# A change to a kernel

A Trainium2 kernel in raw Bass. Each change is traced through the code before it is run; then its result is given, and at the end why.

## The inputs

The reference program's inputs, by name, type and shape:

~~~text
L0_attn_a_x: float32 [1, 1024, 256]
L0_attn_a_wq: float32 [256, 16, 128]
L0_attn_a_wk: float32 [256, 16, 128]
L0_attn_a_wv: float32 [256, 16, 128]
L0_attn_a_wo: float32 [16, 128, 256]
L0_attn_a_q_scale: float32 [128]
L0_attn_a_k_scale: float32 [128]
L0_attn_b_w_attn: float32 [256, 768]
L0_attn_b_b_attn: float32 [768]
L0_attn_b_w_proj: float32 [256, 256]
L0_attn_b_b_proj: float32 [256]
L0_ffn_gate_w: float32 [16, 256]
L0_ffn_w1: float32 [16, 176, 256]
L0_ffn_w2: float32 [16, 256, 176]
L0_ffn_w3: float32 [16, 176, 256]
L0_ffn_sw1: float32 [352, 256]
L0_ffn_sw2: float32 [256, 352]
L0_ffn_sw3: float32 [352, 256]
~~~

## The kernel

This version passes the check below. Parts that the changes do not touch are left out, as marked.

~~~python
from contextlib import ExitStack
import numpy as np
import concourse.bass as bass
from concourse import mybir
F32 = mybir.dt.float32
F32R = mybir.dt.float32r
BF16 = mybir.dt.bfloat16
I32 = mybir.dt.int32
ALU = mybir.AluOpType
ACT = mybir.ActivationFunctionType
AX = mybir.AxisListType
ds = bass.ds
P = 128
N = 1024
E = 256
NT = N // P
NE = E // P
# ... lines 18 to 23 stand in the diff
LN_EPS = 1e-5
RMS_EPS = 1e-6
MASKED = -1e30
class Chain:
    def __init__(self, eng, sem):
        self.eng, self.sem, self.base, self.n = eng, sem, 0, 0
    def begin(self, base):
        self.base, self.n = base, 0
    def __call__(self, ins):
        ins.then_inc(self.sem, 1)
        self.n += 1
        self.eng.wait_ge(self.sem, self.base + self.n)
def after(eng, sem, value):
    if isinstance(value, int) and value <= 0:
        return
    eng.wait_ge(sem, value)
def own_slot(eng, met):
# ... lines 41 to 50 stand in the diff
    rstd = mk.sb("rstd", [P, NT])
    xn = mk.sb("xn", [P, NT, E]) if xn is None else xn
    xps = [mk.ps(f"xps{u}", [P, 2, 2 * P]) for u in range(NT // 2)]
    x_in = [mk.sem(f"x_in{u}") for u in range(2)]
    half_set = mk.sem("half_set")
    var_ready = mk.sem("var_ready")
    rstd_ready = mk.sem("rstd_ready")
    xn_ready = mk.sem("xn_ready")
    transposed = mk.sem("transposed")
    hi_ready = mk.sem("hi_ready")
    lo_ready = mk.sem("lo_ready")
    chain_sem = mk.sem("chain")
    with nc.Block() as block:
        if load is not None or "sync" in more:
            @block.sync
            def _(sp):
                if load is not None:
                    for u in range(2):
                        sp.dma_start(m.x[:, 4 * u:4 * u + 4, :], load[:, 4 * u:4 * u + 4, :]).then_inc(x_in[u], 16)
# ... lines 70 to 72 left out
        def _(pool):
# ... lines 74 to 76 left out
            nc.gpsimd.tensor_tensor(rstd[:], veps[:], minus_half[:], ALU.pow).then_inc(rstd_ready, 1)
            if "pool" in more:
                more["pool"](pool)
# ... lines 80 to 92 stand in the diff
            for t in range(NT):
                nc.vector.tensor_scalar(xn[:, t, :], m.x[:, t, :], mv[:, t, 0:1], rstd[:, t:t + 1],
                                        ALU.subtract, ALU.mult).then_inc(xn_ready, 1)
            for u in range(NT // 2):
                dve.wait_ge(hi_ready, u + 1)
                cols = slice(2 * P * u, 2 * P * (u + 1))
                nc.vector.tensor_tensor(m.xnt_lo[:, :, cols], xps[u][:, :, :], f32(m.xnt_hi[:, :, cols]),
                                        ALU.subtract).then_inc(lo_ready, 1)
# ... lines 101 to 103 left out
        def _(pe):
            for u in range(NT // 2):
                pe.wait_ge(xn_ready, 2 * u + 2)
                for e in range(NE):
                    for j in range(2):
# ... lines 109 to 114 stand in the diff
                more["scalar_first"](act)
            for u in range(NT // 2):
                act.wait_ge(transposed, u + 1)
                cols = slice(2 * P * u, 2 * P * (u + 1))
                if split_f32:
                    nc.scalar.activation(m.xnt[:, :, cols], xps[u][:, :, :], ACT.Copy)
                nc.scalar.activation(m.xnt_hi[:, :, cols], xps[u][:, :, :], ACT.Copy).then_inc(hi_ready, 1)
            if "scalar" in more:
                more["scalar"](act)
def three(nc, out, w_hi, w_lo, x_hi, x_lo, start, stop, **kw):
# ... lines 125 to 131 stand in the diff
    w_raw = [sb(f"w_raw{i}", [P, NE, C3]) for i in range(2)]
    w_hi = sb("w_hi", [P, NE, C3], F32R)
    w_lo = sb("w_lo", [P, NE, C3], F32R)
    wo_raw = sb("wo_raw", [P, HA, E])
# ... lines 136 to 141 stand in the diff
    w_split = sem("w_split")
    def load_first(sp):
        sp.dma_start(w_raw[0][:, :, :], w_qkv[0]).then_inc(w_in[0], 16)
        sp.dma_start(w_raw[1][:, :, :], w_qkv[1]).then_inc(w_in[1], 16)
# ... lines 146 to 151 stand in the diff
    def first_low(pool):
        pool.wait_ge(first_hi, 1)
        nc.gpsimd.tensor_tensor(w_lo[:, :, :], w_raw[0][:, :, :], f32(w_hi[:, :, :]), ALU.subtract).then_inc(w_split, 1)
    with ExitStack() as inner:
        layer_norm(nc, inner, "ln0", m, load=x,
                   more={"sync": load_first, "scalar_first": first_high, "pool": first_low})
# ... lines 158 to 180 left out
    met = sem("met")
# ... lines 182 to 200 left out
    o_lo_out = sem("o_lo_out")
    op_mm = sem("op_mm")
    op_out = sem("op_out")
# ... lines 204 to 210 stand in the diff
            head(c, c, True)
        with eng.Fori(1, PAIRS - 1) as i:
            for c in range(2):
# ... lines 214 to 216 left out
    def bank_of(p, i):
        return pv_ps if isinstance(p, int) and p == 0 and i % 2 else mm_ps
    with nc.Block() as block:
        @block.sync
# ... lines 221 to 234 stand in the diff
                pool.wait_ge(w_in[c], (h // 2 if isinstance(h, int) else h[0]) * 16 + 16)
                after(pool, qkv_mm, (h if isinstance(h, int) else h[1]) * 8)
                own_slot(pool, met)
                nc.gpsimd.tensor_copy(w_hi[:, :, :], w_raw[c][:, :, :]).then_inc(pool_chain.sem, 1)
                pool_chain.n += 1
                pool.wait_ge(pool_chain.sem, pool_chain.base + pool_chain.n)
                nc.gpsimd.tensor_tensor(w_lo[:, :, :], w_raw[c][:, :, :], f32(w_hi[:, :, :]),
                                        ALU.subtract).then_inc(w_split, 1)
            pool_chain = Chain(pool, half_set)
            def prep_batch(p, b):
                tiles = slice(4 * b, 4 * b + 4)
# ... lines 246 to 250 left out
                qk = qkv[:, tiles, 0:2 * DA].rearrange("p t (c d) -> p t c d", d=DA)
                nc.gpsimd.tensor_tensor(qk, qk, rrms[:, tiles, :].unsqueeze(3).broadcast_to([P, 4, 2, DA]),
                                        ALU.mult).then_inc(qk_scaled, 1)
            def prep_v(p, c):
# ... lines 255 to 261 stand in the diff
            prep_batch(0, 0)
# ... lines 263 to 269 stand in the diff
                own_slot(pool, met)
                nc.gpsimd.tensor_copy(wo_hi[:, :], wo_raw[:, ds(h, 1), :].rearrange("p a e -> p (a e)"))\
                    .then_inc(half_set, 1)
                pool_chain.n += 1
                pool.wait_ge(half_set, pool_chain.base + pool_chain.n)
                own_slot(pool, met)
                nc.gpsimd.tensor_tensor(wo_lo[:, :], wo_raw[:, ds(h, 1), :].rearrange("p a e -> p (a e)"),
                                        f32(wo_hi[:, :]), ALU.subtract).then_inc(wo_split, 1)
# ... lines 278 to 300 left out
        def _(act):
# ... lines 302 to 340 left out
            def head(h, par, prep):
                static = isinstance(h, int)
                for t in range(NT):
# ... lines 344 to 356 left out
                        j = (t // 2 + 2) % 4
                        o_out(h * 4 + (t // 2 - 2), j)
                    if prep and t in (3, 5):
# ... lines 360 to 366 stand in the diff
                qk_out(0, 0, b)
            v_out(0, 0)
            exp_of(0, 0, 0, 0)
# ... lines 370 to 374 left out
        def _(dve):
            chain = Chain(dve, chain_sem)
# ... lines 377 to 384 left out
            def mean_squares(p, b):
                tiles = slice(4 * b, 4 * b + 4)
# ... lines 387 to 454 left out
            base = chain.n
            each_head(dve, head)
            pt_out(8 * HA - 1, NT - 1)
            o_out(4 * HA - 2, 2)
            o_out(4 * HA - 1, 3)
# ... lines 460 to 465 stand in the diff
                if i == 0:
                    pe.wait_ge(w_split, p + 1)
                    after(pe, op_out, (p - 2) * 4)
# ... lines 469 to 473 left out
                for e in range(NE):
                    rows = slice(i * P, (i + 1) * P)
# ... lines 476 to 489 left out
            def scores(g, t, c):
                after(pe, s_exp, g - 1)
                for half in range(2):
                    cols = slice(512 * half, 512 * (half + 1))
                    rows = slice(t * P, (t + 1) * P)
# ... lines 495 to 520 left out
            def project(h, j):
# ... lines 522 to 525 left out
                for k in range(2):
                    rows = slice((2 * j + k) * P, (2 * j + k + 1) * P)
# ... lines 528 to 571 left out
            for j in range(4):
                project(HA - 1, j)
def mixture(nc, scope, tag, m, w13, w2a, w2b, shared, more=(), store=None):
    more = dict(more)
    mk = m.inner(scope, tag)
# ... lines 577 to 584 stand in the diff
            more["sync"](sp)
        for c in range(4):
            es = slice(4 * c, 4 * c + 4)
            sp.dma_start(w13_sb[:, es, :, :], w13[:, es]).then_inc(w_in, 16)
        sp.dma_start(w2_sb[:, :, 0, :], w2a).then_inc(w_in, 16)
        sp.wait_ge(w2_zero, 1)
# ... lines 591 to 633 stand in the diff
    b_ht, b_ht_out, b_y, b_y_out = sem("b_ht"), sem("b_ht_out"), sem("b_y"), sem("b_y_out")
    b_stored = [sem(f"b_stored{i}") for i in range(2)]
    a_mm, b_mm, silu_out, h_out, h_t = sem("a_mm"), sem("b_mm"), sem("silu_out"), sem("h_out"), sem("h_t")
    h_hi_out, h_lo_out, y_mm, y_out = sem("h_hi_out"), sem("h_lo_out"), sem("y_mm"), sem("y_out")
    x_out, stored, chain_sem = sem("x_out"), sem("stored"), sem("chain")
    EARLY = 5
    def bc(ap):
        return ap.unsqueeze(2).broadcast_to(G)
    def steps_of_blocks(eng, step):
        fours = (BLOCKS - 5) // 4
        step(1, 1)
        step(2, 2)
        with eng.Fori(0, fours) as i:
            for k in range(3, 7):
                step(i * 4 + k, k % 4)
        for b in range(3 + 4 * fours, BLOCKS - 2):
            step(b, b % 4)
    with nc.Block() as block:
# ... lines 652 to 677 stand in the diff
                    sp.dma_start(store[:, t, :], m.x[:, t, :]).then_inc(stored, 16)
                sp.wait_ge(stored, 16 * NT)
        @block.gpsimd
        def _(pool):
# ... lines 682 to 712 stand in the diff
                act.wait_ge(a_mm, t + 1)
                after(act, h_out, t - 1)
# ... lines 715 to 717 left out
                nc.scalar.activation(ht_hi[t % 2][:, :, :].rearrange("p a b -> p (a b)"), h_ps[0][:, 0:3 * P],
                                     ACT.Copy).then_inc(h_hi_out, 1)
# ... lines 720 to 723 left out
            def xt_out(b, c):
                c %= 2
                act.wait_ge(b_xt, b + 1)
# ... lines 727 to 747 left out
            def step(b, c):
                silu(b + 1, (c + 1) % 4)
                xt_out(b + 2, (c + 2) % 4)
                y_of(b - 1, (c + 3) % 4)
# ... lines 752 to 758 left out
                shared_tile(t)
        @block.vector
# ... lines 761 to 813 stand in the diff
                dve.wait_ge(b_mm, t + 1)
                after(dve, h_t, t - 1)
                V.tensor_tensor(hidden[q][:, 0:F], gated[q][:, :], u_ps[1][:, 0:F], ALU.mult).then_inc(h_out, 1)
                dve.wait_ge(h_hi_out, t + 1)
                V.tensor_tensor(ht_lo[q][:, :, :].rearrange("p a b -> p (a b)"), h_ps[0][:, 0:3 * P],
                                f32(ht_hi[q][:, :, :]).rearrange("p a b -> p (a b)"),
                                ALU.subtract).then_inc(h_lo_out, 1)
            def shared_add(t):
                dve.wait_ge(y_mm, t + 1)
                V.tensor_tensor(m.x[:, t, :], m.x[:, t, :], y_ps[t % 2][:, 0:E], ALU.add).then_inc(y_out, 1)
# ... lines 824 to 830 left out
            def hid(b, c):
# ... lines 832 to 834 left out
                V.tensor_tensor(hid_b[c][:, 0:INTER], act_b[c], u_ps[c][:, INTER:2 * INTER],
                                ALU.mult).then_inc(b_hid, 1)
            def ht_of(b, c):
                c %= 2
                dve.wait_ge(b_ht, b + 1)
# ... lines 840 to 853 stand in the diff
                if t > EARLY:
                    shared_add(t - 1)
# ... lines 856 to 876 stand in the diff
                W = NT * EXPERTS
                ch = chosen[:, :, :].rearrange("p t e -> p (t e)")
                nc.tensor.matmul(out[:, 0:W], m.before[:, :], ch, start=True, stop=False, skip_group_check=True)
# ... lines 880 to 887 left out
            def shared_up(t):
                rows = slice(t * P, (t + 1) * P)
                if t == EARLY:
                    pe.wait_ge(b_hid, BLOCKS)
# ... lines 892 to 972 left out
            def step(b, c):
                up(b + 1, (c + 1) % 4)
                x_t(b + 2, (c + 2) % 4)
                down(b - 1, (c + 3) % 4)
                h_tr(b, c)
# ... lines 978 to 986 left out
def attention_b(nc, scope, m, w, w_proj, b_proj):
    mk = m.inner(scope, "b")
    S = 6 * DB
    VW = 32
    GH = 4
# ... lines 992 to 1005 left out
        zeros_set, v_set = pk.sem("zeros_set"), pk.sem("v_set")
# ... lines 1007 to 1111 left out
    with ExitStack() as inner:
        ak = m.inner(inner, "ba")
        HALF = NT // 2
# ... lines 1115 to 1118 left out
        rest = ak.sb("rest", [P, HALF, GH])
# ... lines 1120 to 1128 left out
        met, parts_zero, vg_ready = ak.sem("met"), ak.sem("parts_zero"), ak.sem("vg_ready")
# ... lines 1130 to 1190 left out
        with nc.Block() as block:
# ... lines 1192 to 1302 left out
            def _(pe):
# ... lines 1304 to 1343 left out
                def times_v(g, n):
                    j, a, half = n // PIECES, n % PIECES // 2, n % 2
                    c, tiles = slots2[j]
# ... lines 1347 to 1359 left out
                def back(g, c, outs):
# ... lines 1361 to 1394 left out
    with ExitStack() as inner:
# ... lines 1396 to 1398 left out
        w_in, hi_set, w_split = ok.sem("w_in"), ok.sem("hi_set"), ok.sem("w_split")
# ... lines 1400 to 1402 left out
        biased, o_t, hi_out, lo_out, y_mm, y_out = (ok.sem("biased"), ok.sem("o_t"), ok.sem("hi_out"), ok.sem("lo_out"),
                                                    ok.sem("y_mm"), ok.sem("y_out"))
        with nc.Block() as block:
# ... lines 1406 to 1418 left out
            def _(dve):
                dve.wait_ge(w_in, 32)
# ... lines 1421 to 1423 left out
                nc.vector.tensor_tensor(m.x[:, :, :], m.x[:, :, :], bias[:, :].unsqueeze(1).broadcast_to([P, NT, E]),
                                        ALU.add).then_inc(biased, 1)
                for u in range(4):
                    dve.wait_ge(hi_out, u + 1)
                    cols = slice(2 * P * u, 2 * P * (u + 1))
                    nc.vector.tensor_tensor(ot_lo[:, :, cols], o_ps[u][:, :, :], f32(ot_hi[:, :, cols]),
                                            ALU.subtract).then_inc(lo_out, 1)
                dve.wait_ge(biased, 1)
# ... lines 1432 to 1437 stand in the diff
                    for e in range(NE):
                        for j in range(2):
                            last = nc.tensor.transpose(o_ps[u][:, e, j * P:(j + 1) * P],
# ... lines 1441 to 1443 left out
                for t in range(NT):
                    pe.wait_ge(lo_out, t // 2 + 1)
                    after(pe, y_out, t - 1)
                    rows = slice(t * P, (t + 1) * P)
# ... lines 1448 to 1451 left out
class SharedExpert:
    def __init__(self, m):
        self.hi13, self.lo13 = m.sb("s13_hi", [P, NE, 2 * F], F32R), m.sb("s13_lo", [P, NE, 2 * F], F32R)
        self.gate = m.sb("gate", [P, NE, EXPERTS])
        self.hi2, self.lo2 = m.sb("s2_hi", [P, 3, E], F32R), m.sb("s2_lo", [P, 3, E], F32R)
    def steps(self, nc, m, gate, s13, s2a, s2b):
# ... lines 1458 to 1462 left out
        def load(sp):
            for (raw, _, _), src in zip(parts, (s13, s2a, s2b)):
                sp.dma_start(raw, src).then_inc(loaded, 16)
            sp.dma_start(self.gate[:, :, :], gate).then_inc(loaded, 16)
# ... lines 1467 to 1474 left out
class AttentionWeights:
# ... lines 1476 to 1479 left out
    def steps(self, nc, m, ones, w_attn, b_attn, rope):
# ... lines 1481 to 1487 left out
        def load(sp):
            sp.dma_start(raw[:, :, :], w_attn).then_inc(loaded, 16)
            sp.dma_start(raw_bias[:, :], b_attn).then_inc(loaded, 16)
            sp.dma_start(turn[:, :, :], rope.broadcast_to([P, 2, E])).then_inc(loaded, 16)
# ... lines 1492 to 1514 left out
        def high(act):
            act.wait_ge(rotated, 2)
            nc.scalar.activation(self.ones[:, :], ones[0:1, :], ACT.Copy)
            for whole, hi, _ in pairs:
                nc.scalar.activation(hi, whole, ACT.Copy).then_inc(hi_set, 1)
        def low(dve):
            dve.wait_ge(hi_set, len(pairs))
            for whole, hi, lo in pairs:
                nc.vector.tensor_tensor(lo, whole, f32(hi), ALU.subtract).then_inc(lo_set, 1)
        return {"sync": load, "pool": rotate, "scalar": high, "vector": low}
class Memory:
    def __init__(self, nc, scope, tag):
        self.nc, self.scope, self.tag = nc, scope, tag
    def inner(self, scope, tag):
        return Memory(self.nc, scope, tag)
    def sb(self, name, shape, dt=F32):
        return self.scope.enter_context(self.nc.sbuf_tensor(f"{self.tag}_{name}", shape, dt))
    def ps(self, name, shape, dt=F32):
        return self.scope.enter_context(self.nc.psum_tensor(f"{self.tag}_{name}", shape, dt))
# ... lines 1534 to 1543 stand in the diff
        m.ident = m.sb("ident", [P, P])
        m.ident_bf = m.sb("ident_bf", [P, P], BF16)
        m.mask = m.sb("mask", [P, P], BF16)
# ... lines 1547 to 1554 stand in the diff
            @block.gpsimd
            def _(pool):
# ... lines 1557 to 1563 left out
                for eye in (m.ident, m.ident_bf):
                    nc.gpsimd.affine_select(out=eye[:, :], in_=eye[:, :], compare_op=ALU.not_equal, fill=1.0,
                                            base=0, pattern=[[-1, P]], channel_multiplier=1)
                nc.gpsimd.affine_select(out=m.mask[:, :], in_=m.mask[:, :], compare_op=ALU.is_ge, fill=MASKED,
                                        base=0, pattern=[[-1, P]], channel_multiplier=1)
                nc.gpsimd.affine_select(out=m.mask_t[:, :], in_=m.mask_t[:, :], compare_op=ALU.is_ge, fill=MASKED,
                                        base=0, pattern=[[1, P]], channel_multiplier=-1)
# ... lines 1571 to 1577 stand in the diff
            with nc.cleanup_on_exit(), ExitStack() as scope:
                mixture(nc, scope, "moe1", m, w13, w2a, w2b, shared,
                        more=weights_b.steps(nc, m.inner(scope, "wb"), m.ones_bf, w_attn, b_attn, rope))
            with ExitStack() as scope:
# ... lines 1582 to 1592 left out
def kernel(**inputs):
# ... lines 1594 to 1597 left out
    def tiles(a):
# ... lines 1599 to 1604 left out
    s13 = np.concatenate([part("L0_ffn_sw1"), part("L0_ffn_sw3")])
    s2 = part("L0_ffn_sw2").T
    arrays = {
# ... lines 1608 to 1617 left out
        "gate": tiles(part("L0_ffn_gate_w").T),
        "w13": np.ascontiguousarray(w13),
        "w2a": np.ascontiguousarray(w2[0:P]),
        "w2b": np.ascontiguousarray(w2[P:INTER]),
# ... lines 1622 to 1630 stand in the diff
    return r.results[0]["out"].transpose(1, 0, 2).reshape(1, N, E)
~~~

## The check

Each version is built for the chip and then run in the instruction-level simulator with its race detector on. The run must end, and the outputs must be finite and agree with the reference within bounds. A version can fail by a data race, a semaphore race, a deadlock, NaN or inf, wrong values, a read of memory that it has not written, or a refusal by the build. The simulator fills memory that was never written with NaN and refuses most reads of bytes that still belong to an earlier tile.

## Change 1, to the kernel above

~~~diff
--- before.py
+++ after.py
@@ -18,6 +18,7 @@
 HA, DA = 16, 128
 HB, DB = 16, 16
 EXPERTS, INTER = 16, 176
+W = E + 1
 BLOCKS = (2 * N + EXPERTS * (P - 1)) // P
 F = 2 * INTER
 F3 = F - 2 * P
@@ -41,10 +42,9 @@
     eng.sem_inc(met, 1)
 def f32(ap):
     return ap.bitcast(F32)
-def layer_norm(nc, scope, tag, m, xn=None, load=None, split_f32=False, more=()):
+def layer_norm(nc, scope, tag, m, xn=None, load=None, split_f32=False, per_pair=None, more=()):
     more = dict(more)
     mk = m.inner(scope, tag)
-    stats = mk.sb("stats", [P, NT, 6])
     mv = mk.sb("mv", [P, NT, 2])
     veps = mk.sb("veps", [P, NT])
     minus_half = mk.sb("minus_half", [P, NT])
@@ -80,13 +80,14 @@
         @block.vector
         def _(dve):
             chain = Chain(dve, chain_sem)
+            if load is not None:
+                for t in range(NT):
+                    if t % 4 == 0:
+                        dve.wait_ge(x_in[t // 4], 16)
+                    last = nc.vector.bn_stats(m.stats[:, t, :], m.x[:, t, :])
+                chain(last)
             for t in range(NT):
-                if load is not None and t % 4 == 0:
-                    dve.wait_ge(x_in[t // 4], 16)
-                last = nc.vector.bn_stats(stats[:, t, :], m.x[:, t, :])
-            chain(last)
-            for t in range(NT):
-                last = nc.vector.bn_aggr(mv[:, t, :], stats[:, t, :])
+                last = nc.vector.bn_aggr(mv[:, t, :], m.stats[:, t, :])
             chain(last)
             nc.vector.tensor_scalar(veps[:], mv[:, :, 1], LN_EPS, None, ALU.add).then_inc(var_ready, 1)
             dve.wait_ge(rstd_ready, 1)
@@ -109,6 +110,12 @@
                         last = nc.tensor.transpose(xps[u][:, e, j * P:(j + 1) * P],
                                                    xn[:, 2 * u + j, e * P:(e + 1) * P], m.ident[:, :])
                 last.then_inc(transposed, 1)
+                if per_pair is not None and u > 0:
+                    pe.wait_ge(hi_ready, u)
+                    per_pair(u - 1)
+            if per_pair is not None:
+                pe.wait_ge(hi_ready, NT // 2)
+                per_pair(NT // 2 - 1)
         @block.scalar
         def _(act):
             if "scalar_first" in more:
@@ -125,7 +132,7 @@
     nc.tensor.matmul(out, w_hi, x_hi, start=start, stop=False, **kw)
     nc.tensor.matmul(out, w_hi, x_lo, start=False, stop=False, **kw)
     return nc.tensor.matmul(out, w_lo, x_hi, start=False, stop=stop, **kw)
-def attention_a(nc, scope, m, x, w_qkv, w_o, q_scale, k_scale, more):
+def attention_a(nc, scope, m, x, w_qkv, w_o, q_scale, k_scale, rank, steps, dest, spare, more):
     mk = m.inner(scope, "a")
     sb, ps, sem = mk.sb, mk.ps, mk.sem
     C3 = 3 * DA
@@ -136,6 +143,8 @@
     wo_hi = sb("wo_hi", [P, E], F32R)
     wo_lo = sb("wo_lo", [P, E], F32R)
     scales = sb("scales", [P, 2])
+    spare_ids = sb("spare_ids", [P, 4], I32)
+    const_loads = 7
     w_in = [sem(f"w_in{i}") for i in range(2)]
     const_in = sem("const_in")
     first_hi = sem("first_hi")
@@ -146,6 +155,8 @@
         sp.dma_start(scales[:, 0:1], q_scale).then_inc(const_in, 16)
         sp.dma_start(scales[:, 1:2], k_scale).then_inc(const_in, 16)
         sp.dma_start(wo_raw[:, :, :], w_o).then_inc(const_in, 16)
+        for tile, src in ((m.rank[:, :], rank), (m.steps[:, :], steps), (m.dest[:, :, :], dest), (spare_ids[:, :], spare)):
+            sp.dma_start(tile, src).then_inc(const_in, 16)
     def first_high(act):
         act.wait_ge(w_in[0], 16)
         nc.scalar.activation(w_hi[:, :, :], w_raw[0][:, :, :], ACT.Copy).then_inc(first_hi, 1)
@@ -204,7 +215,7 @@
     rs_ready = sem("rs_ready")
     chain_sem = sem("chain")
     xs_cleared, zeros_set = sem("xs_cleared"), sem("zeros_set")
-    zeros = sb("zeros", [P, E])
+    blank = sb("blank", [P, 4, W])
     PAIRS = HA // 2
     def each_head(eng, head):
         for c in range(2):
@@ -221,14 +232,17 @@
         def _(sp):
             more["sync"](sp)
             sp.wait_ge(zeros_set, 1)
-            sp.dma_start(m.xs.rearrange("b p c -> p b c"),
-                         zeros[:, :].unsqueeze(1).broadcast_to([P, BLOCKS, E])).then_inc(xs_cleared, 16)
+            for rows in m.xs.values():
+                for k in range(4):
+                    dst = rows[k::4].rearrange("b p c -> p b c")
+                    sp.dma_start(dst, blank[:, k:k + 1, :].broadcast_to([P, dst.shape[1], W]))\
+                        .then_inc(xs_cleared, 16)
             with sp.Fori(1, PAIRS) as i:
                 for c in range(2):
                     sp.wait_ge(w_split, i * 2 + (c - 1))
                     sp.dma_start(w_raw[c][:, :, :],
                                  w_qkv[ds(i * 2 + c, 1)].rearrange("a p e c -> (a p) e c")).then_inc(w_in[c], 16)
-            sp.wait_ge(xs_cleared, 16)
+            sp.wait_ge(xs_cleared, 16 * 8)
         @block.gpsimd
         def _(pool):
             def split_w(h, c):
@@ -255,7 +269,9 @@
                 pool.wait_ge(v_hi_out, p + 1)
                 nc.gpsimd.tensor_tensor(v_lo[c][:, :, :], qkv[:, :, 2 * DA:C3], f32(v_hi[c][:, :, :]),
                                         ALU.subtract).then_inc(v_lo_out, 1)
-            nc.gpsimd.memset(zeros[:, :], 0.0).then_inc(zeros_set, 1)
+            nc.gpsimd.memset(blank[:, :, 0:E], 0.0)
+            pool.wait_ge(const_in, const_loads * 16)
+            nc.gpsimd.tensor_copy(blank[:, :, E:W].bitcast(I32), spare_ids[:, :].unsqueeze(2)).then_inc(zeros_set, 1)
             nc.gpsimd.memset(minus_half[:], -0.5).then_inc(half_set, 1)
             pool_chain.n = 1
             pool.wait_ge(half_set, 1)
@@ -263,7 +279,7 @@
             prep_batch(0, 1)
             split_w(1, 1)
             prep_v(0, 0)
-            pool.wait_ge(const_in, 48)
+            pool.wait_ge(const_in, const_loads * 16)
             base = pool_chain.n
             def split_wo(h):
                 after(pool, op_mm, h * 4)
@@ -360,7 +376,7 @@
                         qk_out(h + 1, 1 - par, (t - 3) // 2)
                     if prep and t == 4:
                         v_out(h + 1, 1 - par)
-            act.wait_ge(const_in, 48)
+            act.wait_ge(const_in, const_loads * 16)
             for i in range(NT):
                 qkv_tile(0, i)
             for b in range(2):
@@ -460,6 +476,9 @@
             invert(HA - 1, 1)
             for j in range(4):
                 project(HA - 1, 1, j)
+                dve.wait_ge(op_out, 4 * HA - 3 + j)
+                for t in (2 * j, 2 * j + 1):
+                    nc.vector.bn_stats(m.stats[:, t, :], m.x[:, t, :])
         @block.tensor
         def _(pe):
             def qkv_tile(p, i):
@@ -577,8 +596,10 @@
     sb, ps, sem = mk.sb, mk.ps, mk.sem
     w13_sb = sb("w13_sb", [P, EXPERTS, NE, 2 * INTER])
     w2_sb = sb("w2_sb", [P, EXPERTS, 2, E])
-    xn = sb("xn", [P, NT, E])
-    w_in, w2_zero = sem("w_in"), sem("w2_zero")
+    rows_sb = [sb(f"rows{i}", [P, NT, W]) for i in range(2)]
+    xn = rows_sb[0][:, :, 0:E]
+    x_ps = [ps("x_ps0", [P, 512])]
+    w_in, w2_zero, logits = sem("w_in"), sem("w2_zero"), sem("logits")
     R2 = INTER - P
     def load_weights(sp):
         if "sync" in more:
@@ -591,43 +612,49 @@
         sp.dma_start(w2_sb[0:R2, :, 1, :], w2b).then_inc(w_in, 16)
     def zero_rows(pool):
         nc.gpsimd.memset(w2_sb[:, :, 1, :], 0.0).then_inc(w2_zero, 1)
+    def gate_pair(u):
+        for t in (2 * u, 2 * u + 1):
+            for e in range(NE):
+                last = nc.tensor.matmul(x_ps[0][:, t * EXPERTS:(t + 1) * EXPERTS], m.xnt[:, e, t * P:(t + 1) * P],
+                                        shared.gate[:, e, :], start=e == 0, stop=e == NE - 1)
+        last.then_inc(logits, 1)
     with ExitStack() as inner:
-        layer_norm(nc, inner, f"{tag}_ln", m, xn=xn, split_f32=True, more={"sync": load_weights, "pool": zero_rows})
+        layer_norm(nc, inner, f"{tag}_ln", m, xn=xn, split_f32=True, per_pair=gate_pair,
+                   more={"sync": load_weights, "pool": zero_rows})
     G = [P, NT, EXPERTS]
-    shifted, prob = sb("shifted", G), sb("prob", G)
-    rank = sb("rank", [P, EXPERTS])
-    hit, pick = sb("hit", G), [sb(f"pick{i}", G) for i in range(2)]
+    shifted, prob, rest = sb("shifted", G), sb("prob", G), sb("rest", G)
+    G2 = [P, 2, NT, EXPERTS]
+    pick, hit2 = sb("pick", G2), sb("hit2", G2)
+    hit = hit2[:, 0]
     chosen = sb("chosen", G, BF16)
-    top = [sb(f"top{i}", [P, NT]) for i in range(2)]
+    top, picked = sb("top", [P, 2, NT]), sb("picked", [P, 2, NT])
     total, rtotal, key = sb("total", [P, NT]), sb("rtotal", [P, NT]), sb("key", [P, NT])
-    slot = [sb(f"slot{i}", [P, NT]) for i in range(2)]
-    slot_i = [sb(f"slot_i{i}", [P, NT], I32) for i in range(2)]
-    steps = sb("steps", [P, NT])
-    over = sb("over", [P, EXPERTS, NT])
-    used = sb("used", [P, EXPERTS])
-    scan = [sb(f"scan{i}", [P, 2 * EXPERTS]) for i in range(2)]
-    base = sb("base", [P, EXPERTS])
+    slot_i = sb("slot_i", [P, 2, NT], I32)
+    over = rest[:, :, :].rearrange("p t e -> p (t e)").rearrange("p (e t) -> p e t", t=NT)
+    scan = [sb(f"scan{i}", [P, 2 * EXPERTS]) for i in range(3)]
     count_b = sb("count_b", [1, BLOCKS, EXPERTS])
     owner = sb("owner", [1, BLOCKS])
     owner_i = sb("owner_i", [1, BLOCKS], I32)
-    xg = [sb(f"xg{i}", [P, E]) for i in range(4)]
+    xg = [sb(f"xg{i}", [P, W]) for i in range(4)]
+    dest_b = [sb(f"dest_b{i}", [P, 1], I32) for i in range(4)]
     xt = [sb(f"xt{i}", [P, NE, P]) for i in range(2)]
     hid_b = [sb(f"hid_b{i}", [P, 2 * P]) for i in range(2)]
     ht_b = [sb(f"ht_b{i}", [P, 2, P]) for i in range(2)]
     y_b = [sb(f"y_b{i}", [P, E]) for i in range(2)]
-    back = [xn, sb("back", [P, NT, E])]
+    back = [rows[:, :, 0:E] for rows in rows_sb]
     gated = [sb(f"gated{i}", [P, F]) for i in range(2)]
     act_b = [g[:, 0:INTER] for g in gated]
     hidden = [sb(f"hidden{i}", [P, 3 * P]) for i in range(2)]
     ht_hi = [sb(f"ht_hi{i}", [P, 3, P], F32R) for i in range(2)]
     ht_lo = [sb(f"ht_lo{i}", [P, 3, P], F32R) for i in range(2)]
     u_ps = [ps(f"u_ps{i}", [P, 512]) for i in range(2)]
-    x_ps = [ps(f"x_ps{i}", [P, 512]) for i in range(2)]
+    x_ps.append(ps("x_ps1", [P, 512]))
     h_ps = [ps(f"h_ps{i}", [P, 512]) for i in range(2)]
     y_ps = [ps(f"y_ps{i}", [P, 512]) for i in range(2)]
-    consts, logits, less_max, exped = sem("consts"), sem("logits"), sem("less_max"), sem("exped")
+    consts, rows_copied, less_max, exped = sem("consts"), sem("rows_copied"), sem("less_max"), sem("exped")
+    dests_set, b_dest, total_set = sem("dests_set"), sem("b_dest"), sem("total_set")
     chosen_set, counted, slots_set, owners_set = sem("chosen_set"), sem("counted"), sem("slots_set"), sem("owners_set")
-    scattered = sem("scattered")
+    scattered, met = sem("scattered"), sem("met")
     gathered = [sem(f"gathered{i}") for i in range(2)]
     xg_in = [sem(f"xg_in{i}") for i in range(4)]
     b_xt, b_xt_out, b_up, b_silu, b_hid = sem("b_xt"), sem("b_xt_out"), sem("b_up"), sem("b_silu"), sem("b_hid")
@@ -652,26 +679,27 @@
         @block.sync
         def _(sp):
             def load(b, c):
-                src = m.xs[ds(b, 1)].rearrange("a p c -> (a p) c")
+                src = m.xs[tag][ds(b, 1)].rearrange("a p c -> (a p) c")
                 sp.dma_start(xg[c][:, :], src).then_inc(xg_in[c], 16)
-            def save(b, c):
-                c %= 2
-                sp.wait_ge(b_y_out, b + 1)
-                dst = m.ys[ds(b, 1)].rearrange("a p c -> (a p) c")
-                sp.dma_start(dst, y_b[c][:, :]).then_inc(b_stored[c], 16)
             sp.wait_ge(scattered, 16 * 2 * NT)
             for b in range(4):
                 load(b, b)
-            sp.wait_ge(b_xt, 1)
-            load(4, 0)
             def step(b, c):
                 if not (isinstance(b, int) and b + 4 >= BLOCKS):
                     sp.wait_ge(b_xt, b + 1)
+                    sp.wait_ge(b_dest, b + 1)
                     load(b + 4, c)
-                save(b - 1, (c + 3) % 4)
+            step(0, 0)
             steps_of_blocks(sp, step)
-            for b in range(BLOCKS - 3, BLOCKS):
-                save(b, b % 2)
+            sp.wait_ge(b_stored[0], 16 * ((BLOCKS + 1) // 2))
+            sp.wait_ge(b_stored[1], 16 * (BLOCKS // 2))
+            results = m.ys[0:2 * N].rearrange("(p t i) c -> p i t c", t=NT, i=2)
+            for h in range(2):
+                tiles = slice(4 * h, 4 * h + 4)
+                for i in range(2):
+                    sp.dma_start(back[i][:, tiles, :], results[:, i, tiles, :]).then_inc(gathered[h], 16)
+            for h in range(2):
+                sp.wait_ge(gathered[h], 32)
             if store is not None:
                 for t in range(NT):
                     sp.wait_ge(x_out, t + 1)
@@ -682,31 +710,37 @@
             for i in range(2):
                 nc.gpsimd.memset(hidden[i][:, F:3 * P], 0.0)
                 nc.gpsimd.memset(hid_b[i][:, INTER:2 * P], 0.0)
+            for i in range(3):
                 nc.gpsimd.memset(scan[i][:, 0:EXPERTS], 0.0)
-            for e in range(EXPERTS):
-                nc.gpsimd.memset(rank[:, e:e + 1], float(EXPERTS - e))
-            for j in range(NT):
-                nc.gpsimd.memset(steps[:, j:j + 1], float(P * j))
             for b in range(BLOCKS):
                 last = nc.gpsimd.memset(count_b[:, b, :], float(b))
             last.then_inc(consts, 1)
+            for i in range(2):
+                nc.gpsimd.tensor_copy(rows_sb[i][:, :, E:E + 1].bitcast(I32), m.dest[:, i, :].unsqueeze(2))\
+                    .then_inc(dests_set, 1)
             if "pool" in more:
                 more["pool"](pool)
+            pool.wait_ge(dests_set, 2)
+            pool.wait_ge(rows_copied, 1)
             pool.wait_ge(slots_set, 1)
             for t in range(NT):
                 for i in range(2):
-                    nc.gpsimd.indirect_dma_start(m.xs.rearrange("b p c -> (b p) c"),
-                                                 bass.IndirectOffsetOnAxis(ap=slot_i[i][:, t:t + 1], axis=0),
-                                                 xn[:, t, :], None).then_inc(scattered, 16)
-            pool.wait_ge(b_stored[0], 16 * ((BLOCKS + 1) // 2))
-            pool.wait_ge(b_stored[1], 16 * (BLOCKS // 2))
-            for t in range(NT):
-                for i in range(2):
-                    nc.gpsimd.indirect_dma_start(back[i][:, t, :], None, m.ys.rearrange("b p c -> (b p) c"),
-                                                 bass.IndirectOffsetOnAxis(ap=slot_i[i][:, t:t + 1], axis=0))\
-                        .then_inc(gathered[t // 4], 16)
+                    nc.gpsimd.indirect_dma_start(m.xs[tag].rearrange("b p c -> (b p) c"),
+                                                 bass.IndirectOffsetOnAxis(ap=slot_i[:, i, t:t + 1], axis=0),
+                                                 rows_sb[i][:, t, :], None).then_inc(scattered, 16)
+            def send(b, c):
+                pool.wait_ge(b_dest, b + 1)
+                pool.wait_ge(b_y_out, b + 1)
+                own_slot(pool, met)
+                nc.gpsimd.indirect_dma_start(m.ys, bass.IndirectOffsetOnAxis(ap=dest_b[c][:, :], axis=0),
+                                             y_b[c % 2][:, :], None).then_inc(b_stored[c % 2], 16)
+            send(0, 0)
+            steps_of_blocks(pool, send)
+            for b in range(BLOCKS - 2, BLOCKS):
+                send(b, b % 4)
         @block.scalar
         def _(act):
+            nc.scalar.activation(rows_sb[1][:, :, 0:E], xn, ACT.Copy).then_inc(rows_copied, 1)
             act.wait_ge(less_max, 1)
             nc.scalar.activation(prob[:, :, :], shifted[:, :, :], ACT.Exp).then_inc(exped, 1)
             def shared_tile(t):
@@ -761,53 +795,56 @@
         def _(dve):
             chain = Chain(dve, chain_sem)
             V = nc.vector
-            dve.wait_ge(logits, 1)
+            dve.wait_ge(logits, NT // 2)
             lg = x_ps[0][:, 0:NT * EXPERTS].rearrange("p (t e) -> p t e", e=EXPERTS)
+            rank = m.rank[:, :].unsqueeze(1).broadcast_to(G)
             chain(V.tensor_reduce(key[:, :], lg, AX.X, ALU.max))
             V.tensor_tensor(shifted[:, :, :], lg, bc(key[:, :]), ALU.subtract).then_inc(less_max, 1)
-            dve.wait_ge(exped, 1)
-            chain(V.tensor_reduce(total[:, :], prob[:, :, :], AX.X, ALU.add))
-            chain(V.reciprocal(rtotal[:, :], total[:, :]))
-            chain(V.tensor_tensor(prob[:, :, :], prob[:, :, :], bc(rtotal[:, :]), ALU.mult))
-            dve.wait_ge(consts, 1)
-            def choose(scores, i):
-                chain(V.tensor_reduce(top[i][:, :], scores[:, :, :], AX.X, ALU.max))
-                chain(V.tensor_tensor(hit[:, :, :], scores[:, :, :], bc(top[i][:, :]), ALU.is_equal))
-                chain(V.tensor_tensor(hit[:, :, :], hit[:, :, :],
-                                      rank[:, :].unsqueeze(1).broadcast_to(G), ALU.mult))
-                chain(V.tensor_reduce(key[:, :], hit[:, :, :], AX.X, ALU.max))
-                chain(V.tensor_tensor(pick[i][:, :, :], hit[:, :, :], bc(key[:, :]), ALU.is_equal))
-            choose(prob, 0)
-            chain(V.scalar_tensor_tensor(out=shifted[:, :, :], in0=pick[0][:, :, :], scalar=-2.0,
-                                         in1=prob[:, :, :], op0=ALU.mult, op1=ALU.add))
-            choose(shifted, 1)
-            V.tensor_tensor(chosen[:, :, :], pick[0][:, :, :], pick[1][:, :, :], ALU.add).then_inc(chosen_set, 1)
+            dve.wait_ge(less_max, 1)
+            chain(V.scalar_tensor_tensor(out=hit, in0=shifted[:, :, :], scalar=0.0, in1=rank,
+                                         op0=ALU.is_equal, op1=ALU.mult))
+            chain(V.tensor_reduce(key[:, :], hit, AX.X, ALU.max))
+            chain(V.tensor_tensor(pick[:, 0], hit, bc(key[:, :]), ALU.is_equal))
+            chain(V.scalar_tensor_tensor(out=rest[:, :, :], in0=pick[:, 0], scalar=MASKED,
+                                         in1=shifted[:, :, :], op0=ALU.mult, op1=ALU.add))
+            chain(V.tensor_reduce(key[:, :], rest[:, :, :], AX.X, ALU.max))
+            chain(V.tensor_tensor(hit, rest[:, :, :], bc(key[:, :]), ALU.is_equal))
+            chain(V.tensor_tensor(hit, hit, rank, ALU.mult))
+            chain(V.tensor_reduce(key[:, :], hit, AX.X, ALU.max))
+            chain(V.tensor_tensor(pick[:, 1], hit, bc(key[:, :]), ALU.is_equal))
+            V.tensor_tensor(chosen[:, :, :], pick[:, 0], pick[:, 1], ALU.add).then_inc(chosen_set, 1)
             dve.wait_ge(counted, 1)
             earlier = x_ps[1][:, 0:NT * EXPERTS].rearrange("p (t e) -> p t e", e=EXPERTS)
             counts = x_ps[1][:, NT * EXPERTS:NT * EXPERTS + EXPERTS]
-            chain(V.tensor_tensor(over[:, :, :], counts.unsqueeze(2).broadcast_to([P, EXPERTS, NT]),
-                                  steps[:, :].unsqueeze(1).broadcast_to([P, EXPERTS, NT]), ALU.is_gt))
-            chain(V.tensor_reduce(used[:, :], over[:, :, :], AX.X, ALU.add))
-            chain(V.tensor_copy(scan[0][:, EXPERTS:2 * EXPERTS], used[:, :]))
+            chain(V.tensor_tensor(over, counts.unsqueeze(2).broadcast_to([P, EXPERTS, NT]),
+                                  m.steps[:, :].unsqueeze(1).broadcast_to([P, EXPERTS, NT]), ALU.is_gt))
+            dve.wait_ge(consts, 1)
+            chain(V.tensor_reduce(scan[0][:, EXPERTS:2 * EXPERTS], over, AX.X, ALU.add))
             for k in range(4):
-                a, b, s = scan[k % 2], scan[(k + 1) % 2], 1 << k
+                a, b, s = scan[(0, 1, 2, 1)[k]], scan[(1, 2, 1, 2)[k]], 1 << k
                 chain(V.tensor_tensor(b[:, EXPERTS:2 * EXPERTS], a[:, EXPERTS:2 * EXPERTS],
                                       a[:, EXPERTS - s:2 * EXPERTS - s], ALU.add))
-            ends = scan[0][:, EXPERTS:2 * EXPERTS]
-            chain(V.tensor_tensor(base[:, :], ends, used[:, :], ALU.subtract))
-            chain(V.scalar_tensor_tensor(out=prob[:, :, :], in0=base[:, :].unsqueeze(1).broadcast_to(G),
+            ends = scan[2][:, EXPERTS:2 * EXPERTS]
+            starts = scan[2][:, EXPERTS - 1:2 * EXPERTS - 1]
+            chain(V.scalar_tensor_tensor(out=rest[:, :, :], in0=starts.unsqueeze(1).broadcast_to(G),
                                          scalar=float(P), in1=earlier, op0=ALU.mult, op1=ALU.add))
-            for i in range(2):
-                chain(V.tensor_tensor(hit[:, :, :], prob[:, :, :], pick[i][:, :, :], ALU.mult))
-                chain(V.tensor_reduce(slot[i][:, :], hit[:, :, :], AX.X, ALU.add))
-                last = V.tensor_copy(slot_i[i][:, :], slot[i][:, :])
-                if i == 0:
-                    chain(last)
-            last.then_inc(slots_set, 1)
+            chain(V.tensor_tensor(hit2[:, :, :, :], rest[:, :, :].unsqueeze(1).broadcast_to(G2), pick[:, :, :, :],
+                                  ALU.mult))
+            chain(V.tensor_reduce(picked[:, :, :], hit2[:, :, :, :], AX.X, ALU.add))
+            V.tensor_copy(slot_i[:, :, :], picked[:, :, :]).then_inc(slots_set, 1)
             chain(V.tensor_tensor(count_b[:, :, :], ends[0:1, :].unsqueeze(1).broadcast_to([1, BLOCKS, EXPERTS]),
                                   count_b[:, :, :], ALU.is_le))
             chain(V.tensor_reduce(owner[:, :], count_b[:, :, :], AX.X, ALU.add))
             V.tensor_scalar(owner_i[:, :], owner[:, :], float(EXPERTS - 1), None, ALU.min).then_inc(owners_set, 1)
+            dve.wait_ge(exped, 1)
+            dve.wait_ge(slots_set, 1)
+            chain(V.tensor_reduce(total[:, :], prob[:, :, :], AX.X, ALU.add))
+            chain(V.reciprocal(rtotal[:, :], total[:, :]))
+            chain(V.tensor_tensor(hit2[:, :, :, :], prob[:, :, :].unsqueeze(1).broadcast_to(G2), pick[:, :, :, :],
+                                  ALU.mult))
+            chain(V.tensor_reduce(picked[:, :, :], hit2[:, :, :, :], AX.X, ALU.add))
+            chain(V.tensor_tensor(top[:, :, :], picked[:, :, :], rtotal[:, :].unsqueeze(1).broadcast_to([P, 2, NT]),
+                                  ALU.mult))
             def shared_tile(t):
                 q = t % 2
                 dve.wait_ge(silu_out, t + 1)
@@ -840,14 +877,22 @@
                 after(dve, b_y, b - 1)
                 V.tensor_copy(ht_b[c][:, :, :].rearrange("p a b -> p (a b)"), h_ps[c][:, 0:2 * P])\
                     .then_inc(b_ht_out, 1)
+            def dest_of(b, c):
+                dve.wait_ge(b_xt, b + 1)
+                if not (isinstance(b, int) and b < 4):
+                    dve.wait_ge(b_stored[c % 2], 16 * (b // 2 - 1) if isinstance(b, int) else (b - c % 2) * 8 - 16)
+                V.tensor_copy(dest_b[c][:, :], xg[c][:, E:E + 1].bitcast(I32)).then_inc(b_dest, 1)
             hid(0, 0)
+            dest_of(0, 0)
             ht_of(0, 0)
             hid(1, 1)
             def step(b, c):
+                dest_of(b, c)
                 ht_of(b, c)
                 hid(b + 1, (c + 1) % 4)
             steps_of_blocks(dve, step)
-            step(BLOCKS - 2, (BLOCKS - 2) % 2)
+            step(BLOCKS - 2, (BLOCKS - 2) % 4)
+            dest_of(BLOCKS - 1, (BLOCKS - 1) % 4)
             ht_of(BLOCKS - 1, (BLOCKS - 1) % 2)
             for t in range(EARLY, NT):
                 shared_tile(t)
@@ -856,21 +901,22 @@
             shared_add(NT - 1)
             dve.wait_ge(y_out, NT)
             for t in range(NT):
-                dve.wait_ge(gathered[t // 4], 16 * 8)
+                dve.wait_ge(gathered[t // 4], 32)
                 for i in range(2):
-                    last = V.scalar_tensor_tensor(out=m.x[:, t, :], in0=back[i][:, t, :], scalar=top[i][:, t:t + 1],
+                    last = V.scalar_tensor_tensor(out=m.x[:, t, :], in0=back[i][:, t, :], scalar=top[:, i, t:t + 1],
                                                   in1=m.x[:, t, :], op0=ALU.mult, op1=ALU.add)
                     if i == 0:
                         chain(last)
                 last.then_inc(x_out, 1)
+                if store is None:
+                    if t:
+                        dve.wait_ge(x_out, t)
+                        V.bn_stats(m.stats[:, t - 1, :], m.x[:, t - 1, :])
+            if store is None:
+                dve.wait_ge(x_out, NT)
+                V.bn_stats(m.stats[:, NT - 1, :], m.x[:, NT - 1, :])
         @block.tensor
         def _(pe):
-            for t in range(NT):
-                for e in range(NE):
-                    last = nc.tensor.matmul(x_ps[0][:, t * EXPERTS:(t + 1) * EXPERTS],
-                                            m.xnt[:, e, t * P:(t + 1) * P], shared.gate[:, e, :],
-                                            start=e == 0, stop=e == NE - 1)
-            last.then_inc(logits, 1)
             def count():
                 pe.wait_ge(chosen_set, 1)
                 out = x_ps[1]
@@ -1432,6 +1478,8 @@
                 for t in range(NT):
                     dve.wait_ge(y_mm, t + 1)
                     nc.vector.tensor_tensor(m.x[:, t, :], m.x[:, t, :], y_ps[t % 2][:, 0:E], ALU.add).then_inc(y_out, 1)
+                    dve.wait_ge(y_out, t + 1)
+                    nc.vector.bn_stats(m.stats[:, t, :], m.x[:, t, :])
             @block.tensor
             def _(pe):
                 for u in range(4):
@@ -1534,10 +1582,11 @@
     def sem(self, name):
         return self.nc.alloc_semaphore(f"{self.tag}_{name}")
 def program(nc, x, w_qkv, w_o, q_scale, k_scale, w_attn, b_attn, rope, w_proj, b_proj, gate, w13, w2a, w2b,
-            s13, s2a, s2b, out):
+            s13, s2a, s2b, rank, steps, dest, spare, out):
     with ExitStack() as ctx:
         m = Memory(nc, ctx, "m")
         m.x = m.sb("x", [P, NT, E])
+        m.stats = m.sb("stats", [P, NT, 6])
         m.xnt = m.sb("xnt", [P, NE, N])
         m.xnt_hi = m.sb("xnt_hi", [P, NE, N], F32R)
         m.xnt_lo = m.sb("xnt_lo", [P, NE, N], F32R)
@@ -1547,8 +1596,12 @@
         m.mask_t = m.sb("mask_t", [P, P], BF16)
         m.before = m.sb("before", [P, P], BF16)
         m.ones_bf = m.sb("ones_bf", [P, P], BF16)
-        m.xs = nc.dram_tensor("sorted_rows", (BLOCKS, P, E), F32, kind="Internal").ap()
-        m.ys = nc.dram_tensor("sorted_results", (BLOCKS, P, E), F32, kind="Internal").ap()
+        m.rank = m.sb("rank", [P, EXPERTS])
+        m.steps = m.sb("steps", [P, NT])
+        m.dest = m.sb("dest", [P, 2, NT], I32)
+        m.xs = {tag: nc.dram_tensor(f"sorted_rows_{tag}", (BLOCKS, P, W), F32, kind="Internal").ap()
+                for tag in ("moe1", "moe3")}
+        m.ys = nc.dram_tensor("results", (2 * N + 4 * P, E), F32, kind="Internal").ap()
         shared = SharedExpert(m)
         made = m.sem("made")
         with nc.Block() as block:
@@ -1571,7 +1624,7 @@
                 nc.gpsimd.affine_select(out=m.before[:, :], in_=m.before[:, :], compare_op=ALU.is_gt, fill=0.0,
                                         base=0, pattern=[[1, P]], channel_multiplier=-1)
         with nc.cleanup_on_exit(), ExitStack() as scope:
-            attention_a(nc, scope, m, x, w_qkv, w_o, q_scale, k_scale,
+            attention_a(nc, scope, m, x, w_qkv, w_o, q_scale, k_scale, rank, steps, dest, spare,
                         more=shared.steps(nc, m.inner(scope, "sh"), gate, s13, s2a, s2b))
         with ExitStack() as until_b:
             weights_b = AttentionWeights(m.inner(until_b, "wb"))
@@ -1622,9 +1675,14 @@
         "s13": tiles(s13.T),
         "s2a": tiles(s2[0:2 * P]),
         "s2b": np.ascontiguousarray(s2[2 * P:F]),
+        "rank": np.tile(EXPERTS - np.arange(EXPERTS, dtype=np.float32), (P, 1)),
+        "steps": np.tile(P * np.arange(NT, dtype=np.float32), (P, 1)),
+        "dest": np.ascontiguousarray(np.arange(2 * N, dtype=np.int32).reshape(P, NT, 2).swapaxes(1, 2)),
+        "spare": np.ascontiguousarray(2 * N + np.arange(4 * P, dtype=np.int32).reshape(4, P).T),
     }
     nc = bacc.Bacc("TRN2", target_bir_lowering=False, num_devices=1)
-    aps = [nc.dram_tensor(f"in_{name}", a.shape, F32, kind="ExternalInput").ap() for name, a in arrays.items()]
+    aps = [nc.dram_tensor(f"in_{name}", a.shape, I32 if a.dtype == np.int32 else F32, kind="ExternalInput").ap()
+           for name, a in arrays.items()]
     out = nc.dram_tensor("out", (P, NT, E), F32, kind="ExternalOutput").ap()
     program(nc, *aps, out)
     r = run_bass_kernel_spmd(nc, [{f"in_{name}": a for name, a in arrays.items()}], core_ids=[0])
~~~

### Trace

1. Hunks in order.
- `W = E + 1` = 257.
- `layer_norm`: gains `per_pair`; `stats` becomes `m.stats`; `bn_stats` runs only with `load`; PE calls `per_pair` behind `hi_ready`.
- `attention_a`: four more loads on `const_in`, `const_loads = 7`; `zeros` becomes `blank` [P,4,W]; eight clearing DMAs on `xs_cleared`; two Pool instructions fill `blank`; `bn_stats` follows `project`.
- `mixture` buffers: `rows_sb`, early `x_ps0`, `gate_pair`, merged `pick`/`hit2`/`top`/`picked`/`slot_i`, `over` aliasing `rest`, three `scan`, wider `xg`, `dest_b`, new semaphores.
- SP: `save` removed, wait on `b_dest`, plain gathers from `m.ys`.
- Pool: destination column, wider scatter, `send`.
- ACT: copy into `rows_sb[1]`.
- DVE: routing rewritten, `dest_of`, `bn_stats` after `x_out`.
- PE: gate matmuls removed.
- `attention_b`: `bn_stats` after `y_out`.
- `program`/`kernel`: new tiles, DRAM tensors, int32 inputs.

2. Constants. BLOCKS = (2048 + 2032) // 128 = 31; `fours` = 6. `steps_of_blocks` covers b = 1, 2, then 3..26 in the loop, then 27, 28, always with c = b % 4. `const_in` gets 3 + 4 DMAs = 112 = `const_loads * 16`. `xs_cleared` gets 2 × 4 × 16 = 128 = `16 * 8`. Both waits take the full count.

3. Is `m.stats` written before every `bn_aggr`? ln0 writes it itself. After attention A, j = 0..3 waits `op_out` ≥ 61..64 and covers tiles 0..7, which matches `op_out` counting 4 per head over 16 heads; the increment itself is left out. moe1 has `store` None: t = 1..7 writes tiles 0..6 after `x_out` ≥ t, and the tail writes tile 7 after ≥ 8. `attention_b` waits `y_out` ≥ t + 1 for each tile. Every later reader has a writer in an earlier block.

4. `gate_pair`. `per_pair(u-1)` runs after `hi_ready` ≥ u. ACT writes `m.xnt` and then `m.xnt_hi`, whose completion increments `hi_ready`; the Trainium skill, page "PSUM — Partial Sum Buffer", calls the ScalarE queue strict FIFO. The removed PE block relied on the block boundary, so this order is now in-queue, closed by `pe.wait_ge(hi_ready, u)` on the later instruction. The groups in `x_ps0` run one after another, each starting with `start`, and finished data survives a bit clear. PSUM during the norm is 4 `xps` banks + 1; afterwards 8. `logits` reaches 4 = `NT // 2`.

5. `blank`. `memset(blank[:, :, 0:E])` and `tensor_copy(blank[:, :, E:W])` write disjoint columns on the same partitions. Only the copy carries `zeros_set`. The old memset carried it directly. The copy is a later instruction on the same queue over the same partitions, and SP reads after `zeros_set` ≥ 1. The printed `scan` memsets are covered in the same way by a later `consts` increment. A residual doubt remains. Block b gets spare set b % 4, with ids 2048 + 128k + p < 2560 rows, in bounds.

6. Routing on DVE. Each step but the write of `owner_i`, which DVE does not touch again, is chained, or is followed by a wait: `less_max`, then `counted` (which follows `chosen_set` through PE), then `slots_set` before `picked` is rewritten. `over` reuses `rest` after its last chained read. The scan runs 0→1→2→1→2, so `ends` is `scan[2]`. `starts` begins at column 15, which is zero from the memset behind `consts`. `top` = picked exp × `rtotal`, equal to the former normalised maxima. ACT reads `shifted`, which is no longer overwritten. `dest[p,i,t]` = 16p + 2t + i matches `(p t i)` with t = 8, i = 2.

7. Scatter. It waits `dests_set` ≥ 2, `rows_copied`, `slots_set`. The column write and ACT's copy touch disjoint columns. The gathers overwrite `rows_sb` much later, after `scattered` = 256 and both `b_stored` totals: 16 even blocks = 256, 15 odd = 240. Pool sends b = 0, 1..28, 29, 30, all 31. `gathered[h]` gets 2 DMAs = 32.

8. `xg` reuse. SP's `load(b+4, c)` waits `b_xt` ≥ b + 1 and `b_dest` ≥ b + 1; the steps run b = 0..26 and load blocks 4..30. `dest_of(b)` reads `xg[c]` after `b_xt` ≥ b + 1, which follows PE's read of the landed tile. That closes both directions.

9. `dest_b` reuse. `dest_of(b)` must follow send(b−4). For b = 4 it waits `b_stored[0]` ≥ 4·8 − 16 = 16 (send 0); b = 5 waits `b_stored[1]` ≥ 16 (send 1); b = 27 waits 16·12 = 192, the twelfth odd send, b = 23. For b = 3 in the loop the value is (3−1)·8 − 16 = 0. The counts name the right sends. Two sends into the same spare set (b and b + 4) are ordered by this wait too.

10. Can a later send fill that count? The Trainium skill, page "DMA: Bandwidth & Descriptors", warns that with two DMAs in flight on one semaphore a partial count can be met by the later one. send(2) on `b_stored[0]` issues after `b_y_out` ≥ 3. `y_of(2)` overwrites `y_b[0]` and so has to wait for send(0) at `b_stored[0]` ≥ 16; its lines are left out, though `b_stored` has the same per-parity counts as under `save`. With that wait, two sends are never in flight together on one semaphore, and the data order holds.

11. Is DVE's new wait ordered against the next increment? `dest_of(4)` waits for 16 on `b_stored[0]`; send(2) raises it to 32. send(2) needs `b_dest` ≥ 3 and `b_y_out` ≥ 3, both reachable from DVE's step(2), so nothing puts DVE's wait before send(2) is issued. The wait can pass at 16 or at any higher value. Because send(2) is issued only after 16 was seen by the writer of `y_b`, any value ≥ 16 includes all of send(0). Pool itself learns this through `b_y_out`, as SP did in `save`. The wait means the same on every schedule, subject to the unprinted wait in step 10.

12. Deadlock? `dest_of(b)` needs `b_xt` ≥ b + 1, and PE transposes two blocks ahead (`x_t(b + 2)`). `x_t(b+4)` needs the load behind `b_dest` b + 1, produced earlier on DVE. send(b−4) needs `y_of(b−4)`, from ACT's step b − 3, which depends on `ht_of(b−4)`. Every edge leads from `dest_of(b)` to block b or a lower one, and `x_t(b)` needs `b_dest` only up to b − 3. The last DVE step passes c = 29 % 4 = 1, so `hid` gets 2 and `ht_of` reduces modulo 2; `hid` indexes `hid_b[c]` of length 2, and the loop already passes 2 and 3, so the omitted lines reduce it.

13. Legality and space. `is_equal` with a scalar, int32 copies of ids below 2^24 and four-dimensional patterns use SBUF operands from partition 0. `own_slot` precedes the Pool DMA inside the loop. `W` inside `count` is local. Growth: `blank` +3 KiB, `rows_sb` +64 B, `hit2` and `rest` about +1 KiB, with `over`, `used` and `base` gone. The attention total cannot be formed from the printed lines.

14. Weighing. No fault follows from the printed lines. The remaining doubts are the in-queue orders in steps 4 and 5, the shared `b_stored` wait, and attention-phase space. The riskiest new access is the rewrite of `dest_b[c]` against a running send, closed by `dve.wait_ge(b_stored[c % 2], ...)`. The forecast is a pass.

Verdict before the run: it passes the check (chance of passing: 62 in 100).

### Result

The version passed the check.

## Why change 1 passed

A near version read memory that it had not written, or went out of bounds:

~~~text
RuntimeError: Attempt to read data for sbuf tensor moe1_rows0 (id: 79) accessed memory that's potentially conflicting with
  - a_pt_hi0 (line 1573, 
~~~

From that version to this one (the hunks that bear on the fault; 14 others are left out):

~~~diff
--- before.py
+++ after.py
@@ -19,5 +19,5 @@
 HB, DB = 16, 16
 EXPERTS, INTER = 16, 176
-W = E + 8
+W = E + 1
 BLOCKS = (2 * N + EXPERTS * (P - 1)) // P
 F = 2 * INTER
~~~

The version holds because every column that the scatter reads has a writer. The Pool scatter reads whole rows, `rows_sb[i][:, t, :]`, all W columns. In `rows0`, the norm's `tensor_scalar` writes columns 0..255 through `xn = rows_sb[0][:, :, 0:E]`, and `tensor_copy(rows_sb[i][:, :, E:E + 1]...)` writes column 256. In `rows1`, ACT's copy writes 0..255 and the same `tensor_copy` writes 256. With `W = E + 1` = 257 these cover the row. The waits on `dests_set` ≥ 2 and `rows_copied` ≥ 1 come before the scatter.

The near version had `W = E + 8` = 264 with the same writers and the same scatter. Columns 257..263, 28 bytes per row, were never written under the name `moe1_rows0`. They still belonged to earlier tiles of the attention phase, among them `a_pt_hi0`, and the message names that one and `moe1_rows0`. It does not name the instruction. The scatter is likely, since the other printed reads of `rows0` stay within `0:E`.

The rule is the simulator's and shows in the message: most reads of bytes that still belong to an earlier tile are refused, this one among them. The scatter line stands in both versions, and only the width protects it here. On a chip the seven stale columns would likely be carried along unused; not run.

The trace in hindsight. Steps 7 to 12 carried the forecast by closing the new waits. Step 7 noted that the two writers of `rows_sb` are disjoint but did not check that they cover all 257 columns read by the scatter, the place where the near version broke; step 14 named `dest_b[c]` as riskiest. Left-out lines carried step 3 (`op_out`), steps 10 and 11 (the wait in `y_of`) and step 12 (the reduction in `hid`). The result settles the attention-phase space. It also shows that the race detector accepted the in-queue orders of steps 4 and 5 and the shared `b_stored` wait; on a chip these are not run.

To carry over. When a tile is widened to carry an extra column and a DMA reads its whole rows, list the column range of every writer and check that together they cover the full declared width before that read.
